# Start of the ScalarE stream: the wait for the epsilon constant and an early Sqrt activation ahead of the first layernorm roots

A Trainium2 kernel in raw Bass, reviewed for correctness before it was run.

## The reference

~~~python
import numpy as np
import jax
import jax.numpy as jnp
def _softmax(x, axis=-1):
    return jax.nn.softmax(x, axis=axis)
def _gelu(x):
    return jax.nn.gelu(x, approximate=True)
def _silu(x):
    return jax.nn.silu(x)
def _sigmoid(x):
    return jax.nn.sigmoid(x)
def _layernorm(x, axis=-1, eps=1e-05):
    m = jnp.mean(x, axis=axis, keepdims=True)
    v = jnp.var(x, axis=axis, keepdims=True)
    return (x - m) / jnp.sqrt(v + eps)
def _scatter_add(tgt, idx, src, axis=0):
    return tgt.at[idx].add(src)
def _segment_sum(src, seg, n):
    return jax.ops.segment_sum(src, seg, n)
kernel_name = 'mk_decoder_preln_d1_seqx_r4_daf4ae'
def setup_inputs(seed: int=0):
    np.random.seed(seed)
    _w = jnp.asarray
    def _rec_inputs():
        import jax
        import jax.numpy as jnp
        _rk = jax.random.key(seed)
        x = -0.000125 + 0.9999 * jax.random.normal(jax.random.fold_in(_rk, 1), (2, 512, 1024), jnp.float32)
        _lenS = 512 - jax.random.randint(jax.random.fold_in(_rk, 7), (2,), 0, max(1, 512 // 4) + 1, jnp.int32)
        _lenS2 = 1024 - jax.random.randint(jax.random.fold_in(_rk, 8), (2,), 0, max(1, 1024 // 4) + 1, jnp.int32)
        _ctx_4096P = jax.random.normal(jax.random.fold_in(_rk, 11), (2, 16, 1024), jnp.float32)
        _ctx_4096c = jax.random.dirichlet(jax.random.fold_in(_rk, 511), 0.3 * jnp.ones((16,), jnp.float32), (2, 1024))
        _ctx_4096t = jnp.einsum('bsk,bkd->bsd', _ctx_4096c, _ctx_4096P)
        _ctx_4096t = _ctx_4096t * jax.lax.rsqrt(jnp.mean(jnp.square(_ctx_4096t)) + 1e-12) * 0.953939
        ctx_4096 = -5.72187e-05 + 0.999849 * (_ctx_4096t + 0.3 * jax.random.normal(jax.random.fold_in(_rk, 611), (2, 1024, 1024), jnp.float32))
        return (x, ctx_4096)
    x, ctx_4096 = _rec_inputs()
    def _L0_attn_setup():
        import jax, jax.numpy as jnp
        import numpy as np
        H = 1024
        D = H // 4
        key = jax.random.key(seed)
        k1, k2, k3, k4, k5 = jax.random.split(key, 5)
        x = jax.random.normal(k1, (4, 1024, H), dtype=jnp.float32)
        s_in = 1.0 / np.sqrt(H)
        Wqkv = jax.random.normal(k2, (H, 3 * D), dtype=jnp.float32) * s_in
        bqkv = jax.random.normal(k3, (3 * D,), dtype=jnp.float32) * 0.01
        Wo = jax.random.normal(k4, (D, H), dtype=jnp.float32) * (1.0 / np.sqrt(D))
        bo = jax.random.normal(k5, (H,), dtype=jnp.float32) * 0.01
        return {'x': x, 'Wqkv': Wqkv, 'bqkv': bqkv, 'Wo': Wo, 'bo': bo}
    _L0_attn_all = _L0_attn_setup()
    _L0_attn_in = {k: v for k, v in _L0_attn_all.items() if k in ('Wqkv', 'bqkv', 'Wo', 'bo')}
    del _L0_attn_all
    def _L0_xattn_setup():
        import jax, jax.numpy as jnp
        import numpy as np
        QMIN = 0.0
        QMAX = 255.0
        def fake_quant(x, scale, zp):
            s = scale.reshape(())
            z = zp.reshape(())
            q = jnp.clip(jnp.round(x / s + z), QMIN, QMAX)
            return (q - z) * s
        key = jax.random.key(seed)
        k1, k2 = jax.random.split(key)
        B, M, K, N = (4, 512, 1024, 1024)
        x1 = jax.random.normal(k1, (B, M, K), dtype=jnp.float32)
        x2 = jax.random.normal(k2, (B, K, N), dtype=jnp.float32)
        x1_scale = jnp.full((1,), 8.0 / 255.0, dtype=jnp.float32)
        x1_zp = jnp.full((1,), 128.0, dtype=jnp.float32)
        x2_scale = jnp.full((1,), 8.0 / 255.0, dtype=jnp.float32)
        x2_zp = jnp.full((1,), 128.0, dtype=jnp.float32)
        return {'x1': x1, 'x2': x2, 'x1_scale': x1_scale, 'x1_zp': x1_zp, 'x2_scale': x2_scale, 'x2_zp': x2_zp}
    _L0_xattn_all = _L0_xattn_setup()
    _L0_xattn_in = {k: v for k, v in _L0_xattn_all.items() if k in ('x1_scale', 'x1_zp', 'x2_scale', 'x2_zp')}
    del _L0_xattn_all
    def _L0_ffn_setup():
        import jax, jax.numpy as jnp
        import numpy as np
        DIM = 1024
        INTER = 3584
        SPARSITY = 64
        RANK = 16
        key = jax.random.key(seed)
        ks = jax.random.split(key, 5)
        B, T = (64, 1)
        x = jax.random.normal(ks[0], (B, T, DIM), dtype=jnp.float32)
        c1_w = jax.random.normal(ks[1], (RANK, DIM), dtype=jnp.float32) * (1.0 / np.sqrt(DIM))
        c2_w = jax.random.normal(ks[2], (INTER, RANK), dtype=jnp.float32) * (1.0 / np.sqrt(RANK))
        w1 = jax.random.normal(ks[3], (INTER, DIM), dtype=jnp.float32) * (1.0 / np.sqrt(DIM))
        w2t = jax.random.normal(ks[4], (INTER, DIM), dtype=jnp.float32) * (1.0 / np.sqrt(INTER))
        return {'x': x, 'c1_w': c1_w, 'c2_w': c2_w, 'w1': w1, 'w2t': w2t}
    _L0_ffn_all = _L0_ffn_setup()
    _L0_ffn_in = {k: v for k, v in _L0_ffn_all.items() if k in ('c1_w', 'c2_w', 'w1', 'w2t')}
    del _L0_ffn_all
    return {'x': x, 'ctx_4096': ctx_4096, 'L0_attn_Wqkv': _L0_attn_in['Wqkv'], 'L0_attn_bqkv': _L0_attn_in['bqkv'], 'L0_attn_Wo': _L0_attn_in['Wo'], 'L0_attn_bo': _L0_attn_in['bo'], 'L0_xattn_x1_scale': _L0_xattn_in['x1_scale'], 'L0_xattn_x1_zp': _L0_xattn_in['x1_zp'], 'L0_xattn_x2_scale': _L0_xattn_in['x2_scale'], 'L0_xattn_x2_zp': _L0_xattn_in['x2_zp'], 'L0_ffn_c1_w': _L0_ffn_in['c1_w'], 'L0_ffn_c2_w': _L0_ffn_in['c2_w'], 'L0_ffn_w1': _L0_ffn_in['w1'], 'L0_ffn_w2t': _L0_ffn_in['w2t']}
def reference(x, ctx_4096, L0_attn_Wqkv, L0_attn_bqkv, L0_attn_Wo, L0_attn_bo, L0_xattn_x1_scale, L0_xattn_x1_zp, L0_xattn_x2_scale, L0_xattn_x2_zp, L0_ffn_c1_w, L0_ffn_c2_w, L0_ffn_w1, L0_ffn_w2t):
    import jax
    import jax.numpy as jnp
    def _L0_attn_ref(x, Wqkv, bqkv, Wo, bo):
        import jax, jax.numpy as jnp
        import numpy as np
        H = 1024
        D = H // 4
        B, S, C = x.shape
        d = C // 4
        qkv = jnp.einsum('bsc,cf->bsf', x, Wqkv) + bqkv
        qkv = qkv.reshape(B, S, 3, d)
        q, k, v = (qkv[:, :, 0], qkv[:, :, 1], qkv[:, :, 2])
        scale = 1.0 / jnp.sqrt(jnp.float32(d)).astype(x.dtype)
        attn = jnp.einsum('bqd,bkd->bqk', q, k) * scale
        attn = jax.nn.softmax(attn, axis=-1)
        out = jnp.einsum('bqk,bkd->bqd', attn, v)
        return jnp.einsum('bqd,dc->bqc', out, Wo) + bo
    def _L0_xattn_ref(x1, x2, x1_scale, x1_zp, x2_scale, x2_zp):
        import jax, jax.numpy as jnp
        import numpy as np
        QMIN = 0.0
        QMAX = 255.0
        def fake_quant(x, scale, zp):
            s = scale.reshape(())
            z = zp.reshape(())
            q = jnp.clip(jnp.round(x / s + z), QMIN, QMAX)
            return (q - z) * s
        q1 = fake_quant(x1, x1_scale, x1_zp)
        q2 = fake_quant(x2, x2_scale, x2_zp)
        return jnp.matmul(q1, q2)
    def _L0_ffn_ref(x, c1_w, c2_w, w1, w2t):
        import jax, jax.numpy as jnp
        import numpy as np
        DIM = 1024
        INTER = 3584
        SPARSITY = 64
        RANK = 16
        B, T, M = x.shape
        xf = x.reshape(B * T, M)
        inter = xf @ c1_w.T @ c2_w.T
        n_blocks = INTER // SPARSITY
        blk = inter.reshape(B * T, n_blocks, SPARSITY)
        idx = jnp.argmax(blk, axis=-1) + jnp.arange(0, INTER, SPARSITY)
        w1_g = w1[idx]
        w2_g = w2t[idx]
        h = jax.nn.relu(jnp.einsum('bkm,bm->bk', w1_g, xf))
        out = jnp.einsum('bk,bkm->bm', h, w2_g)
        return out.reshape(B, T, M)
    x = x + _L0_attn_ref(_layernorm(x, axis=-1), L0_attn_Wqkv, L0_attn_bqkv, L0_attn_Wo, L0_attn_bo)
    x = x + _L0_xattn_ref(_layernorm(x, axis=-1), ctx_4096, L0_xattn_x1_scale, L0_xattn_x1_zp, L0_xattn_x2_scale, L0_xattn_x2_zp)
    x = x + _L0_ffn_ref(_layernorm(x, axis=-1), L0_ffn_c1_w, L0_ffn_c2_w, L0_ffn_w1, L0_ffn_w2t)
    return x
_drawn_inputs = setup_inputs
def setup_inputs(seed=0):
    import zlib
    import numpy as np
    out = dict(_drawn_inputs(seed))
    spreads = {}
    factors = {'L0_attn_bqkv': 3.873,
     'L0_attn_bo': 4.13,
     'L0_ffn_c1_w': 8.0,
     'L0_ffn_c2_w': 8.0,
     'L0_ffn_w1': 8.0,
     'L0_ffn_w2t': 8.0}
    for name, (base, spread) in spreads.items():
        noise = np.random.default_rng([zlib.crc32(name.encode()), seed]).standard_normal(out[name].shape)
        drawn = base * np.exp(spread * noise) if base else spread * noise
        out[name] = jnp.asarray(drawn.astype(out[name].dtype))
    for name, factor in factors.items():
        out[name] = (out[name] * factor).astype(out[name].dtype)
    return out
~~~

## The kernel before

This version passed the check below.

Parts that the change does not touch are left out, as marked.

~~~python
from contextlib import ExitStack
import concourse.bass as bass
from concourse import mybir
P = 128
F32 = mybir.dt.float32
F32R = mybir.dt.float32r
BF16 = mybir.dt.bfloat16
ALU = mybir.AluOpType
ACT = mybir.ActivationFunctionType
AX = mybir.AxisListType
KB = 1024
BANK = 512
U1_BANK = 5
RING = 6
EPS = 1e-5
ROUND = 12582912.0
QMAX = 255.0
CENTRE = 128.0
def job_order():
    both = lambda kind, a: [(kind, a, 0), (kind, a, 1)]
    jobs = both("T1", 0) + both("T1", 1) + both("T1", 2) + [("V", 0, 0)] + both("T1", 3) + [("V", 0, 1)]
    jobs += [("Q", 0, 0), ("Q", 0, 1)] + both("T1", 4) + [("Q", 0, 2)] + both("T1", 5)
# ... lines 23 to 40 left out
JOBS = job_order()
NJ = len(JOBS)
HIDDEN_0 = [(0, 0), (1, 0), (0, 1), (1, 1), (2, 0), (3, 0), (2, 1), (3, 1)]
HIDDEN = [(0, 0), (0, 1), (1, 0), (1, 1), (2, 0), (3, 0), (2, 1), (3, 1)]
CHAINS = [(0, 0, 2), (0, 2, 2), (0, 4, 4), (1, 0, 4), (1, 4, 2), (1, 6, 2), (2, 0, 4), (2, 4, 2), (2, 6, 2)]
W_ORDER = (2, 0, 1)
HI_KINDS = ("T1", "Q", "V", "PT", "O", "T3")
# ... lines 48 to 55 left out
def decoder_layer(nc, x_in, ctx_in, wqkv, bqk, bv, wo, bo, s1, z1, s2, z2, c1, c2, w1, w2, out):
    D = x_in.shape[2]
    NT = x_in.shape[0]
    NB = 2
    TB = NT // NB
    KD = D // P
    HD = wqkv.shape[3]
    DC = HD // P
    RANK = c1.shape[2]
    SLOTS = P // RANK
    BLK = 64
    NG = c2.shape[0]
    GH = c2.shape[2]
    GJ = GH // P
    SB = TB * P
    SCALE = 1.0 / 16.0
# ... lines 72 to 141 left out
    mv = small("mv", [P, NT, 2], F32)
    eps = small("eps", [P, 1], F32)
    sdev = small("sdev", [P, NT], F32)
    rinv = small("rinv", [P, NT], F32)
    newt = small("newt", [P, NT], F32)
# ... lines 147 to 162 left out
    with ExitStack() as ctx:
        bank = [ctx.enter_context(nc.psum_tensor(f"bank{i}", [P, BANK], F32)) for i in range(8)]
# ... lines 165 to 168 left out
        def sem(name):
            return ctx.enter_context(nc.semaphore(name))
# ... lines 171 to 177 left out
        c2_loaded = sem("c2_loaded")
        w_loaded = [sem(f"w_loaded{i}") for i in range(2)]
        stored = sem("stored")
        ident_zeroed = sem("ident_zeroed")
        ident_ready = sem("ident_ready")
        id_b_ready = sem("id_b_ready")
        order_ready = sem("order_ready")
        qp_ready = sem("qp_ready")
        mm_done = sem("mm_done")
        hi_done = sem("hi_done")
        bank_free = sem("bank_free")
        vec = sem("vec")
        mv_done = sem("mv_done")
        eps_ready = sem("eps_ready")
        sdev_ready = sem("sdev_ready")
        rstd_ready = sem("rstd_ready")
        normed = sem("normed")
        vbias_added = sem("vbias_added")
        W_hi_done = sem("W_hi_done")
        W_lo_done = sem("W_lo_done")
        bo_added = sem("bo_added")
        nbias_ready = sem("nbias_ready")
        exp_done = sem("exp_done")
        Wo_hi_done = sem("Wo_hi_done")
        Wo_lo_done = sem("Wo_lo_done")
        ctx_scaled = sem("ctx_scaled")
        ctx_rounded = sem("ctx_rounded")
        q2_done = sem("q2_done")
        q1_rounded = sem("q1_rounded")
        q1_done = sem("q1_done")
        q1T_done = sem("q1T_done")
        q1T_copied = sem("q1T_copied")
        uncentre_ready = sem("uncentre_ready")
        ones_r_ready = sem("ones_r_ready")
        pairs_added = sem("pairs_added")
        summing = sem("summing")
        q2_summed = sem("q2_summed")
        rowbias_ready = sem("rowbias_ready")
        corr_added = sem("corr_added")
        c1_done = sem("c1_done")
        u1_done = sem("u1_done")
        u_stacked = sem("u_stacked")
        w_hi_done = sem("w_hi_done")
        w_lo_done = sem("w_lo_done")
        c2_done = sem("c2_done")
        score_done = sem("score_done")
        score_read = sem("score_read")
        pick_ready = sem("pick_ready")
        maskT_done = sem("maskT_done")
        maskT_copied = sem("maskT_copied")
        relu_masked = sem("relu_masked")
        h_hi_done = sem("h_hi_done")
        def job_bank(*job):
            return bank[nth(*job) % RING]
        PER = 2 * GJ + 2 * NT
        WSEQ = [("w1", 0), ("w1", 1), ("w2", 0), ("w2", 1), ("w1", 2), ("w2", 2), ("w1", 3), ("w2", 3)]
        NW = len(WSEQ)
        UNIT_BANK = [(0, 1, 4, 5, 2, 3)[u % 6] for u in range(2 * NT)]
        def hidden_nth(g, j, half):
            return g * PER + (NJ + hidden_pos(g, j, half))
        def unit_nth(g, u):
            return g * PER + (NJ + 2 * GJ + u)
        def hidden_pos(g, j, half):
            return (HIDDEN_0 if isinstance(g, int) and g == 0 else HIDDEN).index((j, half))
        def prev_unit_on(b):
            return max(u for u in range(2 * NT) if UNIT_BANK[u] == b)
        block = ctx.enter_context(nc.Block())
        @block.sync
        def _(sp):
            def load_x(*tiles):
                for t in tiles:
                    sp.dma_start(x[:, t, :], x_in[t]).then_inc(x_loaded[t], 16)
            def load_W(i):
                for h in range(2):
                    k = slice(h * KD // 2, (h + 1) * KD // 2)
                    sp.dma_start(W_raw[:, i, k, :], wqkv[i][:, k, :]).then_inc(W_loaded[i][h], 16)
            load_x(0, 1)
            load_W(W_ORDER[0])
            load_x(2, 3)
            for dst, src in ((bqk_s[:, :], bqk), (bv_b[:, :], bv.partition_broadcast(P)),
                             (bo_b[:, :], bo.partition_broadcast(P))):
                sp.dma_start(dst, src).then_inc(bias_loaded, 16)
            load_W(W_ORDER[1])
            load_x(4, 5)
            load_W(W_ORDER[2])
            load_x(6, 7)
            for i, src in enumerate((s1, z1, s2, z2)):
                sp.dma_start(qp[:, i:i + 1], src.partition_broadcast(P)).then_inc(qp_loaded, 16)
            sp.wait_ge(mm_done, nth("T1", 7, 1) + 1)
            for i in range(NB * KD):
                if i >= 4:
                    sp.wait_ge(q2_done, i - 3)
                sp.dma_start(ctx_slot[i % 4], ctx_in[i]).then_inc(ctx_loaded[i % 4], 16)
            def load_w(which, j, g, slot):
                src = w1 if which == "w1" else w2
                sp.dma_start(w_raw[:, slot, :], src[g * GJ + j]).then_inc(w_loaded[slot], 16)
            def load_c2(g):
                for i in range(SLOTS):
                    sp.dma_start(c2_raw[RANK * i:RANK * (i + 1), :], c2[g]).then_inc(c2_loaded, 16)
            sp.wait_ge(mm_done, nth("O", 1, 1) + 1)
            load_w(*WSEQ[0], 0, 0)
            load_w(*WSEQ[1], 0, 1)
            sp.wait_ge(mm_done, nth("WO", 7, 1) + 1)
            sp.dma_start(c1_raw[:, :, :], c1).then_inc(c1_loaded, 16)
            sp.wait_ge(q1_done, NT)
            load_c2(0)
            def group(g, last):
                if not last:
                    sp.wait_ge(c2_done, g + 1)
                    load_c2(g + 1)
                for i in range(NW - 2 if last else NW):
                    sp.wait_ge(w_lo_done, g * NW + (i + 1))
                    which, j = WSEQ[(i + 2) % NW]
                    load_w(which, j, g + 1 if i + 2 >= NW else g, i % 2)
            with sp.Fori(0, NG - 1) as g:
                group(g, False)
            group(NG - 1, True)
            for t in range(NT - 1):
                sp.wait_ge(bank_free, unit_nth(NG - 1, 2 * t + 1) + 1)
                sp.dma_start(out[t], x[:, t, :]).then_inc(stored, 16)
            for n in range(2):
                c = slice(n * BANK, (n + 1) * BANK)
                sp.wait_ge(bank_free, unit_nth(NG - 1, 2 * (NT - 1) + n) + 1)
                sp.dma_start(out[NT - 1][:, c], x[:, NT - 1, c]).then_inc(stored, 16)
            sp.wait_ge(stored, 16 * (NT + 1))
        @block.gpsimd
        def _(pool):
            nc.gpsimd.memset(id_f[:, :], 0.0).then_inc(ident_zeroed, 1)
            pool.wait_ge(ident_zeroed, 1)
            nc.gpsimd.affine_select(out=id_f[:, :], in_=id_f[:, :], compare_op=ALU.not_equal, fill=1.0,
                                    base=0, pattern=[[-1, P]], channel_multiplier=1).then_inc(ident_ready, 1)
            for n, i in enumerate(W_ORDER):
                for h in range(2):
                    pool.wait_ge(W_hi_done, 2 * n + h + 1)
                    k = slice(h * KD // 2, (h + 1) * KD // 2)
                    nc.gpsimd.tensor_tensor(W_lo[:, i, k, :], W_raw[:, i, k, :], W_hi[:, i, k, :].bitcast(F32),
                                            ALU.subtract).then_inc(W_lo_done, 1)
            pool.wait_ge(bias_loaded, 48)
            for t in range(NT):
                pool.wait_ge(normed, t + 1)
                nc.gpsimd.tensor_tensor(x[:, t, :], x[:, t, :], bo_b[:, :], ALU.add).then_inc(bo_added, 1)
            SUMS = (KD // 2 - 2) + (KD - 2)
            def sum_q2(b):
                s = q2_sum[:, b, :]
                if b == 0:
                    pool.wait_ge(pairs_added, 1)
                    tiles = [pairs[:, i, :] for i in range(KD // 2)]
                else:
                    pool.wait_ge(q2_done, 2 * KD)
                    tiles = [q2[b][:, i, :] for i in range(KD)]
                add = tiles[0]
                for i in range(1, len(tiles)):
                    if i == len(tiles) - 1:
                        nc.gpsimd.tensor_tensor(s, add, tiles[i], ALU.add).then_inc(q2_summed, 1)
                    else:
                        nc.gpsimd.tensor_tensor(s, add, tiles[i], ALU.add).then_inc(summing, 1)
                        pool.wait_ge(summing, i + (KD // 2 - 2 if b else 0))
                        add = s.bitcast(F32)
            for i in range(NB * KD):
                pool.wait_ge(ctx_rounded, i + 1)
                if i == KD:
                    pool.wait_ge(mm_done, nth("Q", 1, 3) + 1)
                nc.gpsimd.tensor_scalar(q2[i // KD][:, i % KD, :], ctx_slot[i % 4], -(ROUND + CENTRE), 1.0,
                                        ALU.add, ALU.mult).then_inc(q2_done, 1)
                if i == NB * KD - 3:
                    sum_q2(0)
            sum_q2(1)
            def add_corr(t):
                pool.wait_ge(normed, NT + t + 1)
                pool.wait_ge(rowbias_ready, t + 1)
                pool.wait_ge(bank_free, nth("CB", t // TB, 1) + 1)
                nc.gpsimd.tensor_tensor(x[:, t, :], x[:, t, :], corr[:, t // TB, :], ALU.add).then_inc(summing, 1)
                pool.wait_ge(summing, SUMS + t + 1)
                nc.gpsimd.tensor_scalar(x[:, t, :], x[:, t, :], rowbias[:, t:t + 1], 1.0, ALU.add,
                                        ALU.mult).then_inc(corr_added, 1)
            for t in range(NT):
                add_corr(t)
            nc.gpsimd.iota(order[:, :].rearrange("p (b w) -> p b w", w=BLK), pattern=[[0, GH // BLK], [-1, BLK]],
                           base=BLK, channel_multiplier=0,
                           allow_small_or_imprecise_dtypes=True).then_inc(order_ready, 1)
            def cut_w(g, i):
                which, j = WSEQ[i % NW]
                pool.wait_ge(w_hi_done, g * NW + (i + 1))
                hi, lo = (w1_hi[:, j % 2], w1_lo[:, j % 2]) if which == "w1" else (w2_hi[:, j], w2_lo[:, j])
                raw = w_raw[:, i % 2, :]
                if which == "w1":
                    raw = raw.rearrange("p (k m) -> p k m", k=KD)
                nc.gpsimd.tensor_tensor(lo, raw, hi.bitcast(F32), ALU.subtract).then_inc(w_lo_done, 1)
            cut_w(0, 0)
            cut_w(0, 1)
            for i in range(2, NW):
                cut_w(0, i)
            with pool.Fori(1, NG) as g:
                for i in range(NW):
                    cut_w(g, i)
        @block.scalar
        def _(act):
            def roots(rnd, t):
                n = nth_chain(rnd, t)
                s = slice(t, t + CHAINS[n][2])
                if n == 0:
                    act.wait_ge(eps_ready, 1)
                act.wait_ge(mv_done, rnd * NT + s.stop)
                nc.scalar.activation(sdev[:, s], mv[:, s, 1], ACT.Sqrt, bias=eps[:, 0:1],
                                     scale=1.0).then_inc(sdev_ready, 1)
            def norm(rnd, t):
                act.wait_ge(rstd_ready, nth_chain(rnd, t) + 1)
                if rnd == 0 and t >= 2:
                    act.wait_ge(mm_done, nth("T1", t - 2, 1) + 1)
                if rnd == 1 and t < 2:
                    act.wait_ge(q2_done, 2 * KD - 1 + t)
                if rnd == 1 and t >= 2:
                    act.wait_ge(q1_done, t - 1)
                if rnd == 2 and t >= 4:
                    act.wait_ge(mm_done, nth("T3", t - 4, 1) + 1)
                dst = xn3[t % 4][:, :] if rnd == 2 else xn[:, t % 2, :]
                mul, add = (qmul, qadd) if rnd == 1 else (rstd, nmr)
                func = ACT.Relu if rnd == 1 else ACT.Identity
                nc.scalar.activation(dst, x[:, t, :], func, bias=add[:, t:t + 1],
                                     scale=mul[:, t:t + 1]).then_inc(normed, 1)
            def hi_T(rnd, t, h):
                job = ("T1" if rnd == 0 else "T3", t, h)
                act.wait_ge(mm_done, nth(*job) + 1)
                nc.scalar.activation(
                    xT_hi[t // TB][:, 4 * h:4 * h + 4, (t % TB) * P:(t % TB + 1) * P],
                    job_bank(*job)[:, :].rearrange("p (k m) -> p k m", k=4), ACT.Copy).then_inc(hi_done, 1)
            def hi_W(i, h):
                act.wait_ge(W_loaded[i][h], 16)
                k = slice(h * KD // 2, (h + 1) * KD // 2)
                nc.scalar.activation(W_hi[:, i, k, :], W_raw[:, i, k, :], ACT.Copy).then_inc(W_hi_done, 1)
            def hi_Q(b, c):
                act.wait_ge(mm_done, nth("Q", b, c) + 1)
                if b == 0 and c == 0:
                    act.wait_ge(bias_loaded, 48)
                if b == 1 and c == 0:
                    act.wait_ge(W_lo_done, 6)
                dst = (q_hi if c < DC else k_hi)[b]
                nc.scalar.activation(dst[:, c % DC, :], job_bank("Q", b, c)[:, :], ACT.Identity,
                                     bias=bqk_s[:, c:c + 1], scale=1.0).then_inc(hi_done, 1)
            def hi_V(b, i):
                act.wait_ge(vbias_added, 2 * b + i + 1)
                nc.scalar.activation(v_hi[b][:, 2 * i:2 * i + 2, :],
                                     job_bank("V", b, i)[:, :].rearrange("p (t d) -> p t d", t=2),
                                     ACT.Copy).then_inc(hi_done, 1)
            def exp(b, i):
                n = b * TB + i
                act.wait_ge(nbias_ready, n + 1)
                if b == 0 and i == 0:
                    act.wait_ge(mm_done, nth("V", 0, 1) + 1)
                if b == 1:
                    act.wait_ge(mm_done, nth("PT", 0, i) + 1)
                nc.scalar.activation(probs[:, i, :], job_bank("S", b, i)[:, :], ACT.Exp, bias=nbias[:, n:n + 1],
                                     scale=SCALE, accum_out=psum_row[:, n:n + 1]).then_inc(exp_done, 1)
            def hi_PT(b, i):
                act.wait_ge(mm_done, nth("PT", b, i) + 1)
                nc.scalar.activation(pT_hi[:, :, i * P:(i + 1) * P],
                                     job_bank("PT", b, i)[:, :].rearrange("p (k m) -> p k m", k=TB),
                                     ACT.Copy).then_inc(hi_done, 1)
            def hi_O(b, c):
                act.wait_ge(mm_done, nth("O", b, c) + 1)
                nc.scalar.activation(oT_hi[:, c, :], job_bank("O", b, c)[:, :], ACT.Copy).then_inc(hi_done, 1)
            def scale_ctx(i):
                act.wait_ge(ctx_loaded[i % 4], 16 * (i // 4 + 1))
                nc.scalar.activation(ctx_slot[i % 4], ctx_slot[i % 4], ACT.Relu, bias=qp[:, 3:4],
                                     scale=inv2).then_inc(ctx_scaled, 1)
            def copy_q1T(t):
                act.wait_ge(q1T_done, t + 1)
                if t >= 2:
                    act.wait_ge(mm_done, nth("XA", t - 2, 1) + 1)
                nc.scalar.activation(q1T[:, t % 2, :, :], q1T_bank.rearrange("p (k m) -> p k m", k=KD),
                                     ACT.Copy).then_inc(q1T_copied, 1)
            def centre_q1(t):
                act.wait_ge(q1_rounded, t + 1)
                if t == 0:
                    act.wait_ge(uncentre_ready, 1)
                    act.wait_ge(q2_summed, 1)
                if t >= 4:
                    act.wait_ge(q1T_done, t - 3)
                nc.scalar.activation(q1[:, t % 4, :], xn[:, t % 2, :], ACT.Identity, bias=uncentre[:, 0:1], scale=1.0,
                                     accum_out=q1_sum[:, t:t + 1]).then_inc(q1_done, 1)
            def hi_w(g, i):
                which, j = WSEQ[i % NW]
                act.wait_ge(w_loaded[i % 2], g * (16 * NW // 2) + 16 * (i // 2 + 1))
                if which == "w1":
                    gg, jj = (g + i // NW, j - 2) if j >= 2 else (g + i // NW - 1, j + 2)
                    if isinstance(gg, int) and gg < 0:
                        act.wait_ge(mm_done, nth("O", 0, 1) + 1)
                    else:
                        act.wait_ge(mm_done, hidden_nth(gg, jj, 1) + 1)
                    dst = w1_hi[:, j % 2]
                else:
                    act.wait_ge(mm_done, hidden_nth(g, 0, 0))
                    dst = w2_hi[:, j]
                raw = w_raw[:, i % 2, :]
                if which == "w1":
                    raw = raw.rearrange("p (k m) -> p k m", k=KD)
                nc.scalar.activation(dst, raw, ACT.Copy).then_inc(w_hi_done, 1)
            def copy_maskT(g, t):
                act.wait_ge(maskT_done, g * NT + (t + 1))
                if not (isinstance(g, int) and g == 0):
                    act.wait_ge(relu_masked, g * 2 * GJ)
                nc.scalar.activation(maskT[:, :, t * P:(t + 1) * P],
                                     maskT_bank.rearrange("p (j m) -> p j m", j=GJ),
                                     ACT.Copy).then_inc(maskT_copied, 1)
            def hi_h(g, j, half):
                act.wait_ge(relu_masked, g * 2 * GJ + (hidden_pos(g, j, half) + 1))
                nc.scalar.activation(h_hi[:, j, half * SB:(half + 1) * SB], bank[2 * (j % 2) + half][:, :],
                                     ACT.Copy).then_inc(h_hi_done, 1)
            def both(f, *a):
                f(*a, 0)
                f(*a, 1)
            roots(0, 0)
            hi_W(W_ORDER[0], 0)
            norm(0, 0)
            norm(0, 1)
            hi_W(W_ORDER[0], 1)
            both(hi_T, 0, 0)
            both(hi_T, 0, 1)
            roots(0, 2)
            norm(0, 2)
            norm(0, 3)
            both(hi_T, 0, 2)
            both(hi_W, W_ORDER[1])
            hi_V(0, 0)
            both(hi_T, 0, 3)
            both(hi_W, W_ORDER[2])
            hi_V(0, 1)
            roots(0, 4)
            norm(0, 4)
            norm(0, 5)
            hi_Q(0, 0)
            hi_Q(0, 1)
            both(hi_T, 0, 4)
            norm(0, 6)
            hi_Q(0, 2)
            both(hi_T, 0, 5)
            norm(0, 7)
            hi_Q(0, 3)
            both(hi_T, 0, 6)
            both(hi_T, 0, 7)
            for i in range(TB):
                exp(0, i)
            act.wait_ge(qp_ready, 1)
            for i in range(4):
                scale_ctx(i)
            for c in range(4):
                hi_Q(1, c)
                scale_ctx(2 * c + 4)
                scale_ctx(2 * c + 5)
            hi_V(1, 0)
            scale_ctx(12)
            scale_ctx(13)
            hi_V(1, 1)
            act.wait_ge(mm_done, nth("V", 1, 1) + 1)
            act.dma_start(Wo_raw[:, :, :], wo).then_inc(Wo_loaded, 16)
            for i in range(TB):
                hi_PT(0, i)
            act.wait_ge(Wo_loaded, 16)
            nc.scalar.activation(Wo_hi[:, :, :], Wo_raw[:, :, :], ACT.Copy).then_inc(Wo_hi_done, 1)
            for i in range(TB):
                exp(1, i)
            scale_ctx(14)
            scale_ctx(15)
            hi_O(0, 0)
            hi_O(0, 1)
            for i in range(TB):
                hi_PT(1, i)
            hi_O(1, 0)
            hi_O(1, 1)
            roots(1, 0)
            norm(1, 0)
            norm(1, 1)
            centre_q1(0)
            norm(1, 2)
            centre_q1(1)
            copy_q1T(0)
            norm(1, 3)
            centre_q1(2)
            copy_q1T(1)
            roots(1, 4)
            centre_q1(3)
            norm(1, 4)
            norm(1, 5)
            copy_q1T(2)
            centre_q1(4)
            centre_q1(5)
            roots(1, 6)
            copy_q1T(3)
            norm(1, 6)
            norm(1, 7)
            centre_q1(6)
            copy_q1T(4)
            centre_q1(7)
            copy_q1T(5)
            copy_q1T(6)
            roots(2, 0)
            norm(2, 0)
            norm(2, 1)
            copy_q1T(7)
            norm(2, 2)
            norm(2, 3)
            roots(2, 4)
            both(hi_T, 2, 0)
            both(hi_T, 2, 1)
            norm(2, 4)
            norm(2, 5)
            hi_w(0, 0)
            both(hi_T, 2, 2)
            both(hi_T, 2, 3)
            roots(2, 6)
            both(hi_T, 2, 4)
            norm(2, 6)
            norm(2, 7)
            both(hi_T, 2, 5)
            both(hi_T, 2, 6)
            both(hi_T, 2, 7)
            hi_w(0, 1)
            hi_w(0, 2)
            hi_w(0, 3)
            for t in range(3):
                copy_maskT(0, t)
            copy_maskT(0, 3)
            hi_h(0, 0, 0)
            hi_h(0, 1, 0)
            hi_w(0, 4)
            hi_w(0, 5)
            copy_maskT(0, 4)
            hi_w(0, 6)
            copy_maskT(0, 5)
            copy_maskT(0, 6)
            copy_maskT(0, 7)
            for n, (j, half) in enumerate(HIDDEN_0[2:]):
                hi_h(0, j, half)
                if n == 2:
                    hi_w(0, 7)
            with act.Fori(0, NG - 1) as g:
                for t in range(NT - 1):
                    copy_maskT(g + 1, t)
                    if t == 2:
                        hi_w(g, NW)
                    if t == 4:
                        hi_w(g, NW + 1)
                hi_w(g + 1, 2)
                hi_w(g + 1, 3)
                copy_maskT(g + 1, NT - 1)
                both(hi_h, g + 1, 0)
                hi_w(g + 1, 4)
                hi_w(g + 1, 5)
                both(hi_h, g + 1, 1)
                hi_w(g + 1, 6)
                hi_w(g + 1, 7)
                for j, half in HIDDEN[4:]:
                    hi_h(g + 1, j, half)
        @block.vector
        def _(dve):
            chained = [0]
            def link(ins, off=0):
                chained[0] += 1
                ins.then_inc(vec, 1)
                dve.wait_ge(vec, chained[0] + off)
            def free(ins):
                ins.then_inc(bank_free, 1)
            def stats_of(t, kind=None):
                for n in range(2):
                    if kind:
                        dve.wait_ge(bank_free, nth(kind, t, n) + 1)
                    ins = nc.vector.bn_stats(stats[:, t, 6 * n:6 * n + 6], x[:, t, n * BANK:(n + 1) * BANK])
                link(ins)
                nc.vector.bn_aggr(mv[:, t, :], stats[:, t, :]).then_inc(mv_done, 1)
            def norm_scale(rnd, t):
                n = nth_chain(rnd, t)
                s = slice(t, t + CHAINS[n][2])
                mean, var = mv[:, s, 0], mv[:, s, 1]
                dve.wait_ge(sdev_ready, n + 1)
                link(nc.vector.reciprocal(rinv[:, s], sdev[:, s]))
                link(nc.vector.scalar_tensor_tensor(newt[:, s], rinv[:, s], -0.5, rinv[:, s], ALU.mult, ALU.mult))
                link(nc.vector.scalar_tensor_tensor(newt[:, s], var, EPS, newt[:, s], ALU.add, ALU.mult))
                link(nc.vector.scalar_tensor_tensor(rstd[:, s], newt[:, s], 1.5, rinv[:, s], ALU.add, ALU.mult))
                ins = nc.vector.scalar_tensor_tensor(nmr[:, s], mean, -1.0, rstd[:, s], ALU.mult, ALU.mult)
                if rnd == 1:
                    link(ins)
                    nc.vector.tensor_scalar(qmul[:, s], rstd[:, s], inv1, None, ALU.mult)
                    ins = nc.vector.tensor_scalar(qadd[:, s], nmr[:, s], inv1, qp[:, 1:2], ALU.mult, ALU.add)
                ins.then_inc(rstd_ready, 1)
            def lo_T(rnd, t):
                for h in range(2):
                    job = ("T1" if rnd == 0 else "T3", t, h)
                    dve.wait_ge(hi_done, nth_hi(*job) + 1)
                    k, m = slice(4 * h, 4 * h + 4), slice((t % TB) * P, (t % TB + 1) * P)
                    free(nc.vector.tensor_tensor(
                        xT_lo[t // TB][:, k, m], job_bank(*job)[:, :].rearrange("p (k m) -> p k m", k=4),
                        xT_hi[t // TB][:, k, m].bitcast(F32), ALU.subtract))
            def lo_Q(b, c):
                dve.wait_ge(hi_done, nth_hi("Q", b, c) + 1)
                hi, lo = (q_hi, q_lo) if c < DC else (k_hi, k_lo)
                free(nc.vector.scalar_tensor_tensor(
                    lo[b][:, c % DC, :], job_bank("Q", b, c)[:, :], bqk_s[:, c:c + 1],
                    hi[b][:, c % DC, :].bitcast(F32), ALU.add, ALU.subtract))
            def lo_V(b, i):
                pv = job_bank("V", b, i)[:, :].rearrange("p (t d) -> p t d", t=2)
                dve.wait_ge(mm_done, nth("V", b, i) + 1)
                nc.vector.tensor_tensor(
                    pv, pv, bv_b[:, :].rearrange("p (o d) -> p o d", o=1).to_broadcast([P, 2, HD]),
                    ALU.add).then_inc(vbias_added, 1)
                dve.wait_ge(hi_done, nth_hi("V", b, i) + 1)
                free(nc.vector.tensor_tensor(v_lo[b][:, 2 * i:2 * i + 2, :], pv,
                                             v_hi[b][:, 2 * i:2 * i + 2, :].bitcast(F32), ALU.subtract))
            def maxima(b):
                for i in range(TB):
                    n = b * TB + i
                    dve.wait_ge(mm_done, nth("S", b, i) + 1)
                    link(nc.vector.reduce_max(smax[:, n:n + 1], job_bank("S", b, i)[:, :], AX.X))
# ... lines 690 to 790 left out
            def add_unit(g, u):
# ... lines 792 to 794 left out
                free(nc.vector.tensor_tensor(x[:, t, c], bank[UNIT_BANK[u]][:, :], x[:, t, c], ALU.add))
            nc.vector.memset(eps[:, :], EPS).then_inc(eps_ready, 1)
            nc.vector.memset(uncentre[:, :], -(ROUND + CENTRE)).then_inc(uncentre_ready, 1)
            def first_stats(*tiles):
# ... lines 799 to 1253 left out
def kernel(x, ctx_4096, L0_attn_Wqkv, L0_attn_bqkv, L0_attn_Wo, L0_attn_bo, L0_xattn_x1_scale, L0_xattn_x1_zp,
# ... lines 1255 to 1260 left out
    B, S, D = x.shape
    HD = D // 4
# ... lines 1263 to 1282 left out
    args = [nc.dram_tensor(n, a.shape, mybir.dt.from_np(a.dtype), kind="ExternalInput").ap() for n, a in arrays.items()]
    out = nc.dram_tensor("out", (nt, P, D), F32, kind="ExternalOutput").ap()
# ... lines 1285 to 1288 left out
~~~

## The change

The first layernorm needs a Sqrt on ScalarE, and the first use of a function from a new table set pays for an activation table load. The change issues a one-column Sqrt on the epsilon tile as soon as that constant is written, so the table load overlaps the input DMAs and the first statistics. The wait on `eps_ready` moves out of `roots` to the head of the stream, where it covers both the early Sqrt and every later use of `eps`. The early result goes into `sdev[:, 0:1]`, which the real root of the first chain then overwrites.

~~~diff
--- before.py
+++ after.py
@@ -374,10 +374,8 @@
         def _(act):
             def roots(rnd, t):
                 n = nth_chain(rnd, t)
                 s = slice(t, t + CHAINS[n][2])
-                if n == 0:
-                    act.wait_ge(eps_ready, 1)
                 act.wait_ge(mv_done, rnd * NT + s.stop)
                 nc.scalar.activation(sdev[:, s], mv[:, s, 1], ACT.Sqrt, bias=eps[:, 0:1],
                                      scale=1.0).then_inc(sdev_ready, 1)
             def norm(rnd, t):
@@ -485,8 +483,10 @@
                                      ACT.Copy).then_inc(h_hi_done, 1)
             def both(f, *a):
                 f(*a, 0)
                 f(*a, 1)
+            act.wait_ge(eps_ready, 1)
+            nc.scalar.activation(sdev[:, 0:1], eps[:, 0:1], ACT.Sqrt)
             roots(0, 0)
             hi_W(W_ORDER[0], 0)
             norm(0, 0)
             norm(0, 1)
~~~

## The check

The check is the build for the chip, then a run in the instruction-level simulator with its race detector on. The run must end, and the outputs must be finite and agree with the reference within bounds. The ways it can end:

A. it passes
B. a data race: two accesses to the same memory (SBUF, PSUM or DRAM) that nothing orders, a PSUM bank conflict among them
C. a semaphore race: a wait that different increments can meet, or an increment or clear that is not ordered with a wait and can change what the wait sees
D. deadlock or hang: instructions wait on each other for ever, whether the build finds the cycle, the simulator stops, or the run times out
E. NaN or inf turns up in an output or on the way
F. wrong values: finite, but they differ from the reference by more than the check allows
G. a read of memory that was never written or still holds another tile's data, or an access out of bounds
H. the build refuses the kernel: no space, an operand or instruction that the hardware rules do not allow, or a check of the builder such as low-precision accumulation
I. the chip stops the program with an error

## The review, before the run

The change touches `eps`, `eps_ready`, `sdev` and the order of the first ScalarE instructions. No other engine's stream changes.

**`eps` and `eps_ready`.** `nc.vector.memset(eps[:, :], EPS).then_inc(eps_ready, 1)` is the only visible increment, and no wait is visible before it in the VectorE stream. ScalarE now runs `act.wait_ge(eps_ready, 1)` once, before the early Sqrt. Every later `roots` follows that wait in program order, so removing the conditional wait leaves no unordered read of `eps`. `roots(0, 0)` was already the first ScalarE work and already held this wait, so no new cycle can form. Safe.

**Counts.** The early Sqrt carries no `then_inc`. `sdev_ready` still rises once per chain, and `norm_scale` still waits for `n + 1`. An increment here would have released VectorE early, and there is none. `mv_done`, `rstd_ready` and `normed` are unchanged. Safe.

**Shapes and values.** Output and input are both `[P, 1]` fp32. sqrt(1e-5) is about 0.00316, which is finite. The default scale and bias should be one and zero. Every other non-Copy activation shown passes its bias as a tile, so the default bias is a new form here; it is a small build risk. If the writes land in order, `roots(0, 0)` replaces column 0 before any use.

**`sdev` against VectorE.** `link(nc.vector.reciprocal(rinv[:, s], sdev[:, s]))` follows `dve.wait_ge(sdev_ready, n + 1)`. That increment belongs to the later activation on the same FIFO engine, so its completion also covers the early one. The kernel relies on the same reasoning in `stats_of`, where only the second `bn_stats` is linked. Safe.

**`sdev` against ScalarE itself.** This is the place that deserves the least trust. The early Sqrt writes `sdev[:, 0:1]`. The first chain is `(0, 0, 2)`, so `roots(0, 0)` writes `sdev[:, 0:2]`. Column 0 of all 128 partitions is written twice by two consecutive activations.

The only wait between them is `act.wait_ge(mv_done, rnd * NT + s.stop)`, which is `mv_done >= 2`. That semaphore is raised by VectorE's `bn_aggr`. VectorE does not wait on ScalarE for it: its inputs are the x loads and its own `link` chain. The early Sqrt has no semaphore at all, so no chain of increments and waits runs from its completion to the start of the second write. Timing separates them by the length of the x DMA, but that is not an ordering edge.

Same-engine issue order does not show that the earlier instruction is complete when the next one starts on these pipelined engines. The Trainium skill's VectorE page measures stale same-engine read-after-write without a semaphore, for a ScalarE accumulator output too. Write-after-write on a FIFO engine is milder and probably harmless on silicon, but a happens-before detector needs an edge.

The rest of the kernel behaves as if that edge is required. `norm` in round 1 has ScalarE wait on its own `q1_done` before rewriting `xn[:, t % 2, :]`, although `centre_q1(t - 2)` precedes it in the same queue. VectorE links each step of `norm_scale` whose result a later step reads, and GpSimd waits on its own `summing`. No other unguarded same-engine overwrite is visible. Later rewrites of `sdev`, such as `roots(1, 0)`, are ordered through `sdev_ready`, VectorE and the later `mv_done`.

A scratch column of its own, or an increment on the early Sqrt with a wait before `roots(0, 0)`, would close this. The remaining doubt is whether the detector exempts overwrites by one in-order engine.

A 0.34, B 0.58, C 0.01, D 0.01, E 0.01, F 0.01, G 0.01, H 0.03, I 0.00

Forecast: B

## The result

The version failed with a data race.

~~~text
RaceCondition: Single-core race (core 0)
WRITE(sdev_118) without proper synchronization with prior op WRITE(sdev_118) which is Activation instruction #1, but this WRITE is only synchronized with Activation instructions through #0.
Prior Instruction I-524 : ACT Activation wait:S[eps_ready]>=1 out=[dt.float32@sdev_118_set:[[8, 128], [1, 1]]] in=[dt.float32@eps_117_set:[[1, 128], [1, 1]], 0, 1, 0] func=ActivationFunctionType.Sqrt 
Current Instruction I-526 : ACT Activation wait:S[mv_done]>=2 out=[dt.float32@sdev_118_set:[[8, 128], [1, 2]]] in=[dt.float32@mv_116_set+1:[[16, 128], [2, 2]], dt.float32@eps_117_set:[[1, 128], [1, 1]], 1, 0] func=ActivationFunctionType.Sqrt  update:S[sdev_ready]++1
~~~

## The repair

A later version passed the same check. Against the failing version:

~~~diff
--- before.py
+++ after.py
@@ -135,18 +135,19 @@
         smalls[0] += (size + 31) // 32 * 32 / KB
         return t
     id_f = small("id_f", [P, P], F32)
     id_b = small("id_b", [P, P], BF16)
     bqk_s = small("bqk_s", [P, 2 * DC], F32)
     uncentre = small("uncentre", [P, 1], F32)
     stats = small("stats", [P, NT, 12], F32)
     mv = small("mv", [P, NT, 2], F32)
     eps = small("eps", [P, 1], F32)
+    eps_root = small("eps_root", [P, 1], F32)
     sdev = small("sdev", [P, NT], F32)
     rinv = small("rinv", [P, NT], F32)
     newt = small("newt", [P, NT], F32)
     rstd = small("rstd", [P, NT], F32)
     nmr = small("nmr", [P, NT], F32)
     qp = small("qp", [P, 4], F32)
     qd = small("qd", [P, 8], F32)
     inv1, inv2, s12, d1, d2, cs, rb_mul, rb_add = (qd[:, i:i + 1] for i in range(8))
     smax = small("smax", [P, NT], F32)
@@ -479,19 +480,19 @@
                                      ACT.Copy).then_inc(maskT_copied, 1)
             def hi_h(g, j, half):
                 act.wait_ge(relu_masked, g * 2 * GJ + (hidden_pos(g, j, half) + 1))
                 nc.scalar.activation(h_hi[:, j, half * SB:(half + 1) * SB], bank[2 * (j % 2) + half][:, :],
                                      ACT.Copy).then_inc(h_hi_done, 1)
             def both(f, *a):
                 f(*a, 0)
                 f(*a, 1)
             act.wait_ge(eps_ready, 1)
-            nc.scalar.activation(sdev[:, 0:1], eps[:, 0:1], ACT.Sqrt)
+            nc.scalar.activation(eps_root[:, :], eps[:, 0:1], ACT.Sqrt)
             roots(0, 0)
             hi_W(W_ORDER[0], 0)
             norm(0, 0)
             norm(0, 1)
             hi_W(W_ORDER[0], 1)
             both(hi_T, 0, 0)
             both(hi_T, 0, 1)
             roots(0, 2)
             norm(0, 2)
~~~

## Which parts matter

Each of these was run through the same check:

- only the part of the repair at lines 144 to 144 (from `sdev = small("sdev", [P, NT], F32)`) of the failing version: failed with a data race, as before

## Why

The change puts a second write to `sdev` at the head of the ScalarE stream and leaves nothing that orders it before the first real one. The early instruction is `nc.scalar.activation(sdev[:, 0:1], eps[:, 0:1], ACT.Sqrt)`. It waits for `eps_ready` and carries no `then_inc`.

The next line is `roots(0, 0)`. `CHAINS` begins with `(0, 0, 2)`, so `s` is columns 0 and 1, and the activation writes `sdev[:, 0:2]`. Column 0 of all 128 partitions is therefore written by both instructions.

The tool message matches this operand by operand. The prior write, I-524, has out pattern `[[8, 128], [1, 1]]`, which is one column, and waits on `S[eps_ready]>=1`. The current write, I-526, has `[[8, 128], [1, 2]]`, which is two columns. It waits on `S[mv_done]>=2`, which is `rnd * NT + s.stop` with `rnd` 0 and `s.stop` 2.

With no drain between the two, an order between them would have to come from a semaphore whose rise shows that I-524 is complete. I-524 has no update in the message, and no other ScalarE activation comes between the two, so no wait ahead of I-526 can stand for its completion. `mv_done` is raised by VectorE's `bn_aggr`, and its reaching 2 says nothing about I-524. The message says so: the current write "is only synchronized with Activation instructions through #0", while the prior one is "Activation instruction #1". Program order on the same engine did not count as an edge.

The version before had no such pair. There `roots(0, 0)` was the first ScalarE instruction, so it was the first write to `sdev`. The other half of the change, moving the `eps_ready` wait out of `roots`, is not part of the fault. The repaired version keeps it and passes.

The repair sends the early result to a tile of its own. The line that removes the race is `nc.scalar.activation(eps_root[:, :], eps[:, 0:1], ACT.Sqrt)`, because the early Sqrt then shares no output byte with `roots(0, 0)`. The declaration `eps_root = small("eps_root", [P, 1], F32)` is needed only to give that line its destination. Run alone it failed with the same data race, as it must, since the early Sqrt still wrote `sdev`.

This is a cure and not a silencing: the overlap is gone rather than hidden. The early Sqrt was issued for its effect on the engine, not for its value, and no line of the repair reads `eps_root`.

An alternative would keep `sdev` as the destination, put an increment on the early Sqrt and have ScalarE wait for it before `roots(0, 0)`. That was not run.

The evidence does not settle whether the two writes can land out of order on hardware. It also does not show how much time the early table load saves, since no timing is given.

## On a chip

Nothing shown settles whether a chip would be harmed: the skill pages call ScalarE's queue strict FIFO and measure stale same-engine reads after writes, but no page measures the order in which overlapping writes by two consecutive activations land. If the early write did land last, and before VectorE's `reciprocal` read the column, column 0 would hold about 0.00316, the root of `EPS`, and the first tile's normalisation scale would start from a wrong root.

## The review in hindsight

The review forecast B and named the pair of writes that the tool reported. The deciding step was to ask what the one wait between them stands for: "VectorE does not wait on ScalarE for it", and "The early Sqrt has no semaphore at all". From there it refused to take issue order as proof of completion.

It backed this with the kernel's own habit. It pointed to ScalarE waiting on its own `q1_done` in `norm`, VectorE's `link` and GpSimd's `summing`, all same-engine waits that would be needless if queue order were enough.

The doubt it left open, "whether the detector exempts overwrites by one in-order engine", is answered by the run for these two activations: it does not. Its small worry about the default bias is closed too: I-524 was accepted with plain numbers in place of a bias tile. The scratch destination it proposed is what the repair does.

## What to carry to other kernels

When an instruction is added only for a side effect, such as an early activation to bring in a table, check where its unwanted result goes. If that destination is written again, the later write needs a wait or an explicit drain that stands for the first one's completion, even on the same engine where that is ScalarE, VectorE or GpSimd; a wait on another engine's progress does not serve unless that progress depends on the first write's completion. A destination that no other instruction touches takes this overlap away, as in the passing version.
